# A change to a kernel

A Trainium2 kernel in Tile. Each change is traced through the code before it is run; then its result is given, and at the end why.

## The inputs

From the reference program:

~~~python
kernel_name = 'mk_conv_seq_d2_conv_nchw1024_94f0dd'
~~~

The reference program's inputs, by name, type and shape:

~~~text
x: float32 [4, 1024, 32, 32]
L0_conv_w_qkv: float32 [3072, 1024]
L0_conv_b_qkv: float32 [3072]
L0_conv_q_norm_w: float32 [1024]
L0_conv_k_norm_w: float32 [1024]
L0_conv_w_proj: float32 [1024, 1024]
L0_conv_norm_out_w: float32 [1024]
L1_conv_w1: float32 [256, 1024, 1, 1]
L1_conv_b1: float32 [256]
L1_conv_g1: float32 [256]
L1_conv_be1: float32 [256]
L1_conv_w2: float32 [256, 256, 3, 3]
L1_conv_b2: float32 [256]
L1_conv_g2: float32 [256]
L1_conv_be2: float32 [256]
L1_conv_w3: float32 [1024, 256, 1, 1]
L1_conv_b3: float32 [1024]
L1_conv_g3: float32 [1024]
L1_conv_be3: float32 [1024]
L1_conv_residual_scale: float32 [1]
~~~

## The kernel

This version passes the check below. Parts that the changes do not touch are left out, as marked.

~~~python
from collections import deque
from contextlib import ExitStack
import numpy as np
import concourse.bass as bass
import concourse.tile as tile
from concourse import mybir
from concourse.masks import make_identity
from concourse._compat import with_exitstack
F32 = mybir.dt.float32
AF = mybir.ActivationFunctionType
ALU = mybir.AluOpType
AX = mybir.AxisListType
PSUM = bass.MemoryType.PSUM
DRAM = bass.MemoryType.DRAM
P = 128
B, C, H, W = 4, 1024, 32, 32
N = H * W
NT = C // P
HD = 64
NHP = C // (2 * HD)
CH = 512
NCH = N // CH
# ... lines 23 to 41 left out
NH = NT // 2
NG = NT // 2
QH = P // 4
# ... lines 45 to 47 left out
QT = CH // 2
DEN_MIN, DEN_MAX = 1e-9, 1e15
@with_exitstack
def layers_kernel(ctx, tc, x, wblk, w2, w3, vecs, cos, sin, out):
# ... lines 52 to 54 left out
    program(tc, x, wblk, w2, w3, vecs, cos, sin, out, bad)
    shifted = nc.values_load(bad[0:1, 0:1], min_val=0, max_val=P)
    with tc.If(shifted > 0):
        program(tc, x, wblk, w2, w3, vecs, cos, sin, out, None)
@with_exitstack
def program(ctx, tc, x, wblk, w2, w3, vecs, cos, sin, out, bad):
    nc = tc.nc
    u = "f" if bad is not None else "s"
    ctx.enter_context(tc.manual_schedule(engines={mybir.EngineType.PE, mybir.EngineType.Pool}))
    const = ctx.enter_context(tc.tile_pool(name=f"const{u}", bufs=1))
# ... lines 65 to 69 left out
    halves = const.tile([P, QH], F32, name="halves")
    nc.vector.memset(halves, 0.0)
    nc.vector.memset(halves[: P // 2, : QH // 2], 1.0)
    nc.vector.memset(halves[P // 2 :, QH // 2 :], 1.0)
# ... lines 74 to 109 left out
    h2stats = const.tile([P, NPT, B * NCH, nc.vector.BN_STATS_DIM], F32, name="h2stats")
    h1stats = const.tile([P, NPT, B * NCH, nc.vector.BN_STATS_DIM], F32, name="h1stats")
    wd = dram.tile([4 * NG, len(SUMS), P, NH * P], F32, name=f"wd{u}")
    wd2 = dram.tile([4, len(OUTER), len(SUMS), P, CH], F32, name=f"wd2{u}")
    gd = dram.tile([3, 4, P, CH], F32, name=f"gd{u}")
    u34d = dram.tile([2, 4, P, CH], F32, name=f"u34d{u}")
    dens = dram.tile([P, CH], F32, name=f"dens{u}")
    inv_d = dram.tile([3 * B, N], F32, name=f"inv_d{u}")
    norms_done = list(range(3 * B))
    with tc.tile_pool(name=f"st{u}", bufs=2) as st, ExitStack() as s:
        tp = s.enter_context(tc.tile_pool(name=f"tp{u}", bufs=1))
# ... lines 121 to 128 left out
        cosT = tp.tile([P, N], F32, tag="cos", name="cosT")
        sinT = tp.tile([P, N], F32, tag="sin", name="sinT")
        def load_tables(queue):
            for i in range(2):
                queue.dma_start(sinT[i::2, :], sin[1 - i :: 2, :])
            queue.dma_start(cosT, cos)
        ident = None
        if bad is None:
# ... lines 137 to 139 left out
        half = [slice(c * CH, (c + 1) * CH) for c in range(NCH)]
        psum = {}
        open_pools = ExitStack()
        def psum_for(stage):
            open_pools.close()
            psum.clear()
            sizes = {
                "proj": [("o1", [P, CH], 4), ("o2", [P, CH], 4)],
                "att": [("sc", [P, 2, CH], 3), ("cx", [P, 2, CH], 1)],
            }[stage]
            for name, shape, bufs in sizes:
                pool = open_pools.enter_context(
                    tc.tile_pool(name=f"{name}{u}{nc.next_id()}", bufs=bufs, space=PSUM, reuse_waits="tile")
# ... lines 153 to 157 left out
        def temp(name):
            return tmp.tile([P, CH], F32, tag="tmp", name=name)
# ... lines 160 to 164 left out
        def chunk(name):
            return wring.tile([P, NH, P], F32, tag="w", name=name)
        def flat(t):
            return t.rearrange("p a b -> p (a b)")
        def block(base, f, ih, name):
            t = chunk(f"w_{name}")
            nc.sync.dma_start(flat(t), wblk[base + f][:, ih * NH * P : (ih + 1) * NH * P])
# ... lines 172 to 186 left out
        later, waiting = [], deque()
# ... lines 188 to 192 left out
        def product_done(share=1.0):
            pace["at"] += share
            pace["room"] = min(pace["room"] + share, 1.2)
            due = [s for at, s in sorted(later, key=lambda e: e[0]) if at <= pace["at"]]
            later[:] = [(at, s) for at, s in later if at > pace["at"]]
            for step in due:
                step()
            while waiting and pace["room"] > 0 and not pace["hold"]:
                next_waiting()
# ... lines 202 to 205 left out
        def rest(leave=0):
            while later or len(waiting) > leave:
                product_done()
        def sums(ts, bs, i):
            at, low = slice(i, i + 2), slice(i + NH, i + NH + 2)
# ... lines 211 to 216 left out
        def queue_sums(ts, bs):
            for i in range(0, NH, 2):
                waiting.append((7 * TT, lambda i=i: sums(ts, bs, i)))
        def project(b, base, bs, ts, outs, bias, squares, tag, w1=None):
            right = {
                "A11": lambda i: bs[:, i, half[0]], "A12": lambda i: bs[:, i + NH, half[0]],
                "S2": lambda i: ts[1][:, i, :], "S1": lambda i: ts[0][:, i, :],
                "S3": lambda i: bs[:, i, half[1]], "S4": lambda i: bs[:, i + NH, half[1]],
                "A22": lambda i: ts[2][:, i, :],
            }
            def product(o, w, name, first, last):
                r = right[name]
                for i in range(NH):
                    nc.tensor.matmul(
                        o, w[:, i, :], r(i), start=first and i == 0, stop=last and i == NH - 1,
                        skip_group_check=True,
                    )
            def take(out, o, c):
                if c is None:
# ... lines 236 to 244 left out
            if w1 is None:
                w1 = [block(base, g, ih, f"{tag}_{b}_{g}_{ih}") for ih in range(2) for g in range(NG)]
            w2, mine = {}, {}
            for g in range(NG):
# ... lines 249 to 251 left out
                product_done()
            for g in range(NG):
# ... lines 254 to 258 left out
                product_done()
                if g == 1:
                    w2[0] = operands(base, 0, f"{tag}_{b}_0b")
            for g in range(NG):
# ... lines 263 to 267 left out
                product_done()
# ... lines 269 to 272 left out
                product_done()
# ... lines 274 to 279 left out
                product_done()
# ... lines 281 to 283 left out
                product_done()
# ... lines 285 to 287 left out
                product_done()
        def quarters(of, ob, tb, oq, tq, tokens=False):
            if tokens:
                return of[:, 4 * tb + 2 * tq : 4 * tb + 2 * tq + 2, ob * CH + oq * QT : ob * CH + (oq + 1) * QT]
            return of[:, 4 * ob + 2 * oq : 4 * ob + 2 * oq + 2, tb * CH + tq * QT : tb * CH + (tq + 1) * QT]
        def quarter(t, base, k, oq, iq, queue=nc.sync):
            ob, ih = {"A11": (0, 0), "A12": (0, 1), "A22": (1, 1)}.get(OUTER[k], (None, None))
            if ob is None:
                at = base // NT * NG + 2 * oq
                src = wd[at : at + 2, SUMS.index(OUTER[k]), :, iq * QT : (iq + 1) * QT]
            else:
                at = base + ob * NG + 2 * oq
                src = wblk[at : at + 2][:, :, ih * CH + iq * QT : ih * CH + (iq + 1) * QT]
# ... lines 301 to 313 left out
        def prepare_blocks(base, g, alloc, queue):
            a11, a12, a21, a22 = a = alloc(f"blk_{base}_{g}")
            for i, t in enumerate(a):
                ih = i % 2
                queue.dma_start(t, wblk[base + g + NG * (i // 2)][:, ih * NH * P : (ih + 1) * NH * P])
# ... lines 319 to 356 left out
        def project2(b, which, base, right, room, spare, first, dest, tokens, tag, ready):
# ... lines 358 to 399 left out
            def whole(c, h):
                ob, tb = (int(i) - 1 for i in c)
                if tokens:
                    return dest[:, 4 * tb + 2 * h : 4 * tb + 2 * h + 2, ob * CH : (ob + 1) * CH]
# ... lines 404 to 415 left out
            def start(k):
# ... lines 417 to 420 left out
                product_done(H2)
            def second(k):
# ... lines 423 to 425 left out
                product_done(H2)
# ... lines 427 to 432 left out
            for k in range(len(OUTER)):
# ... lines 434 to 438 left out
                product_done(H2)
# ... lines 440 to 443 left out
                product_done(H2)
# ... lines 445 to 448 left out
                elif ahead:
# ... lines 450 to 453 left out
                product_done(H2)
                if more:
                    second(k + 1)
                elif ahead:
# ... lines 458 to 460 left out
                product_done(H2)
# ... lines 462 to 467 left out
                product_done(H2)
            if tokens:
                while later:
                    product_done(H2)
            pace["hold"] = False
        def qk_proj(b, base, bs, ts, bias, dst, tag, w1=None, two=None, bias_later=False):
# ... lines 474 to 477 left out
            def squares(at, c, bias=None):
                bias = 0.0 if bias is None else bias
# ... lines 480 to 489 left out
            if two is None:
# ... lines 491 to 520 left out
                if k < 2:
                    e[3 - k] = quarters(dest, 0, 1, 1, 1 - k, tokens)
                    return e[0], e[1], e[2], e[3]
                return e[0], e[1], right(k, 0, 1), e[2 + k % 2]
            def spare(k, oq, tq):
                return right(1, k % 2, 1) if (oq, tq) == (0, 1) else right(1, oq, 0)
            return right, room, spare
        def beside(bs, ts, units, odd):
            def room(k):
                at = 8 + 4 * ((k + odd) % 2)
                return units[at : at + 4]
            def spare(k, oq, tq):
                return units[2 * (k % 2)] if (oq, tq) == (0, 1) else units[4 + 2 * oq]
            return operand(bs, ts), room, spare
        def inverse_rms(total, eps, scale, name, then):
            r = temp(f"rms_{name}")[:, :QT]
            row = inv_d[norms_done.pop(0)]
            def root():
                o = bank("o2" if name in ("q_0", "k_0") else "o1", f"ss_{name}")[:, :QT]
                for q in range(4):
                    nc.tensor.matmul(
                        o[q * QH : (q + 1) * QH, :], ones[:, :QH], total[:, q * QT : (q + 1) * QT],
                        start=True, stop=True,
                    )
                nc.scalar.activation(r, o, AF.Sqrt, bias=eps, scale=scale)
                after(0.5, invert)
            def invert():
                spend(3 * TT)
                nc.vector.reciprocal(r, r)
                nc.gpsimd.dma_start(row.rearrange("(q t) -> q t", q=4), r[::QH, :])
                nc.gpsimd.dma_start(total, row.partition_broadcast(P))
                after(2.5, then)
            after(4, root)
        def rope(b, dst, total, eps, scale, w, tag, biased=True):
            def tables():
                for t in (sinT, cosT):
                    nc.vector.tensor_tensor(t, t, total, ALU.mult)
            def turn(f):
                k, other = dst[:, f, :], big_temp(f"{tag}s_{b}_{f}")
                for i, (t, table) in enumerate(((other, sinT), (k, cosT))):
                    if w is not None:
                        nc.vector.scalar_tensor_tensor(t, k, w[i][:, f : f + 1], table, ALU.mult, ALU.mult)
                    elif biased:
                        nc.vector.tensor_tensor(t, k, table, ALU.mult)
                    else:
                        nc.vector.scalar_tensor_tensor(t, k, col("bq", f), table, ALU.add, ALU.mult)
                for i in range(2):
                    nc.gpsimd.dma_start(dst[i::2, f, :], other[1 - i :: 2, :], accum_op=ALU.add)
                if f == NT - 1 and (b, tag) != (B - 1, "k"):
                    load_tables(nc.gpsimd)
                    pace["tables"] = pace["at"] + (4.3 if b == 1 else 3.7)
            def then():
                if pace["at"] < pace["tables"]:
                    after(pace["tables"] - pace["at"], then)
                    return
                waiting.append((4 * TT, tables))
                for f in range(NT):
                    waiting.append((4 * TT, lambda f=f: turn(f)))
            inverse_rms(total, eps, scale, f"{tag}_{b}", then)
        def shifts(q_all, k_all, n, hp, c):
            rows = []
            for j in range(2):
                d = slice(j * HD, (j + 1) * HD)
                row = temp(f"row_{n}_{j}")[0:1, :]
                for t in range(CH // P):
                    sc = bank("sc", f"sm_{n}_{j}_{t}")
                    q = q_all[d, hp, c * CH + t * P : c * CH + (t + 1) * P]
                    for kh in range(N // CH):
                        nc.tensor.matmul(sc[:, kh], q, k_all[d, hp, half[kh]], start=True, stop=True)
                    m = acc.tile([P, 1], F32, tag="m", name=f"m_{n}_{j}_{t}")
                    nc.vector.tensor_reduce(m, sc.rearrange("p a k -> p (a k)"), AX.X, ALU.max, negate=True)
                    o = bank("sc", f"mt_{n}_{j}_{t}")[:, 0]
                    nc.tensor.matmul(o[0:1, :P], m, ident, start=True, stop=True)
                    nc.vector.tensor_copy(row[:, t * P : (t + 1) * P], o[0:1, :P])
                rows.append(row)
            return rows
        def mean_of_v(q_all, c, hp, w, engine=nc.gpsimd):
            cx = q_all[:, hp, half[c]]
            nc.vector.tensor_tensor(cx, cx, w, ALU.mult)
            engine.tensor_scalar(cx, cx, col("bv", hp), None, ALU.add)
# ... lines 601 to 607 stand in the diff
                n = f"{b}_{c}_{hp}"
                rows = shifts(q_all, k_all, n, hp, c) if bad is None else None
                probs = []
                for t in range(N // P):
                    p = probs_[:, t]
                    sc = bank("sc", f"sc_{n}_{t}")
                    for keys in (low, high):
                        for j, d in enumerate((low, high)):
                            nc.tensor.matmul(
                                sc[keys, j], k_all[d, hp, t * P + keys.start : t * P + keys.stop], q_all[d, hp, at],
                                start=True, stop=bad is not None,
                            )
                    if bad is None:
                        for j in range(2):
                            nc.tensor.matmul(sc[:, j], ones[0:1, :], rows[j], start=False, stop=True)
                    nc.scalar.activation(p, sc, AF.Exp)
                    if t == (3 if b == 0 and (c, hp) != (NCH - 1, NHP - 2) else 1) and late:
                        late.pop(0)()
                    if t in (5, 6) and biases:
                        biases.pop(0)()
# ... lines 628 to 637 stand in the diff
                        load_parts()
                    if t == 1:
                        nc.vector.tensor_tensor(d_, probs[0], p, ALU.add)
                    elif t > 1:
                        nc.vector.tensor_tensor(d_, d_, p, ALU.add)
                    probs.append(p)
                if (c, hp) == (NCH - 1, NHP - 1):
                    then()
                o = bank("cx", f"cx_{n}")
                for t in range(N // P):
                    for j in range(2):
                        h0 = (2 * hp + j) * HD
                        for i, keys in enumerate((low, high)):
                            nc.tensor.matmul(
                                o[j * HD : (j + 1) * HD, i], v[keys, t, h0 : h0 + HD], probs[t][keys, j],
                                start=(t == 0), stop=(t == N // P - 1),
                            )
                cx = q_all[:, hp, at]
                nc.scalar.copy(cx, o[:, 0])
                if b == 0 and (c, hp) != (NCH - 1, NHP - 1):
                    other = temp(f"cx_{n}")
                    nc.scalar.copy(other, o[:, 1])
                    nc.gpsimd.dma_start(cx, other, accum_op=ALU.add)
                else:
                    contexts.append((cx, o[:, 1]))
                if contexts and b == 0:
                    add_context(*contexts.pop(0))
                if not fold:
                    sums_.append(d_)
                if hp % 2 == min(b, 1) or c == NCH - 1 and (hp == NHP - 1 or fold_two and hp == NHP - 2):
                    for r in ready:
                        if b > 0:
                            mean_of_v(q_all, *r)
                        elif (c, hp) == (NCH - 1, NHP - 1):
                            mean_of_v(q_all, *r, nc.vector)
                        else:
# ... lines 674 to 680 stand in the diff
                            (c * NHP + hp + 2 - c, lambda n=n, hp=hp, home=home: sum_of_eight(b, c, n, hp, home, ready))
                        )
                if half_done and half_done[0][0] <= c * NHP + hp:
                    half_done.pop(0)[1]()
                if slow:
                    slow.pop(0)()
                if waiting:
                    next_waiting()
                slots = NCH * NHP - 2
                if extra and steps_in_all == 0 and hp > 0:
                    extra.pop(0)()
                for _ in range(len(extra) - -(-steps_in_all * max(slots - 1 - c * NHP - hp, 0) // slots) if steps_in_all else 0):
                    extra.pop(0)()
                if contexts and b > 0:
                    add_context(*contexts.pop(0))
                if eights and eights[0][0] <= c * NHP + hp:
                    eights.pop(0)[1]()
                if hp % 2 == 0 or fold:
                    continue
                if (c, hp) == (NCH - 1, NHP - 1):
                    def last(ds=sums_):
                        last_inverses(b, c, hp, n, sums_of_four(n, ds), ready)
                    if b + 1 < B:
                        after(0.5, last)
                    else:
                        last()
                else:
                    late.append(lambda n=n, hp=hp, ds=sums_: inverses(b, c, hp, n, sums_of_four(n, ds), ready))
                sums_ = []
        def sums_of_four(n, sums_):
            dn = bank("o2", f"dn_{n}") if "o2" in psum else bank("sc", f"dn_{n}")[:, 0]
            for i, d_ in enumerate(sums_):
                for j in range(2):
                    q = slice((2 * i + j) * QH, (2 * i + j + 1) * QH)
                    nc.tensor.matmul(dn[q, :], ones[:, :QH], d_[:, j], start=True, stop=True)
            return dn
        half_done, eights, biases = [], [], []
        def add_context(cx, other):
            nc.vector.tensor_tensor(cx, cx, other, ALU.add)
        def mean_and_bias(q_all, c, hp, w):
            cx = q_all[:, hp, half[c]]
            nc.vector.tensor_tensor(cx, cx, w, ALU.mult)
            biases.append(lambda: nc.scalar.activation(cx, cx, AF.Identity, bias=col("bv", hp)))
        low, high = slice(0, P // 2), slice(P // 2, P)
        def halve(hp, d_, home):
            if hp % 2 == 0:
                nc.gpsimd.dma_start(home[low], home[high], accum_op=ALU.add)
            else:
                nc.gpsimd.dma_start(home[high], d_[high])
                nc.gpsimd.dma_start(home[high], d_[low], accum_op=ALU.add)
# ... lines 731 to 737 stand in the diff
            few, rows = to_few(n, k, 8, r[:: QH // 2, :])
            def invert():
                nc.vector.reciprocal(few, few)
                nc.sync.dma_start(rows, few)
                for i in range(2):
                    at = k + 4 * i
                    spread(c, hp - 2 + 2 * i, n + f"_{i}", ready, [dens[at : at + 2, :], dens[at + 2 : at + 4, :]])
            half_done.append((c * NHP + hp + 3 - c, invert))
        def to_few(n, k, rows_, r):
            nc.sync.dma_start(dens[k : k + rows_, :], r)
            per = rows_ * CH // P
            few = st.tile([P, 8 * CH // P], F32, tag="few", name=f"few_{n}")[:, :per]
            rows = dens[k : k + rows_, :].rearrange("r (a t) -> (r a) t", t=per)
            nc.sync.dma_start(few, rows)
            return few, rows
        def inverses(b, c, hp, n, dn, ready):
            r = temp(f"rec_{n}")
            k = 2 * ((b * NCH + c) * NHP + hp - 1)
            nc.scalar.copy(r, dn)
            few, rows = to_few(n, k, 4, r[::QH, :])
            def invert():
                nc.vector.reciprocal(few, few)
                nc.sync.dma_start(rows, few)
                spread(c, hp, n, ready, [dens[k + j : k + j + 3 : 2, :] for j in range(2)])
            half_done.append((c * NHP + hp + (1.5 if hp < NHP - 3 or c < NCH - 1 else 1) if b == 0 else 0, invert))
        def last_inverses(b, c, hp, n, dn, ready):
            k = 2 * ((b * NCH + c) * NHP + hp - 1)
            r = temp(f"rec_{n}")
            nc.scalar.copy(r, dn)
            nc.vector.reciprocal(r, r)
            nc.gpsimd.dma_start(dens[k : k + 4, :], r[::QH, :])
            spread(c, hp, n, ready, [dens[k + j : k + j + 3 : 2, :] for j in range(2)], nc.gpsimd)
        def spread(c, hp, n, ready, rows, queue=nc.sync):
            w = big_temp(f"inv_{n}")
            for j in range(2):
                queue.dma_start(
                    w[j * HD : (j + 1) * HD, :].rearrange("p (i t) -> p i t", i=2), rows[j].partition_broadcast(HD)
                )
            for i in range(2):
                ready.append((c, hp - 1 + i, w[:, half[i]]))
        def o_norm(b, total, ys):
            def norm(f):
                y = ys[:, f, :]
                nc.vector.scalar_tensor_tensor(y, y, col("ow", f), total, ALU.mult, ALU.mult)
                nc.gpsimd.dma_start(x1d[f, :, b * N : (b + 1) * N], y)
            def then():
                waiting.extend([(2 * TT, lambda f=f: norm(f)) for f in range(NT)])
            inverse_rms(total, eps_rms, 1.0 / C, f"y_{b}", then)
        def last_norm(b, total, ys):
            def norm(f):
                y = ys[:, f, :]
                nc.vector.scalar_tensor_tensor(y, y, col("ow", f), total, ALU.mult, ALU.mult)
                nc.gpsimd.dma_start(y, x[b, f * P : (f + 1) * P, :], accum_op=ALU.add)
                if f == NT - 1:
                    for i in range(NT):
                        nc.gpsimd.dma_start(x1d[i, :, b * N : (b + 1) * N], ys[:, i, :])
            def then():
                waiting.extend([(2 * TT, lambda f=f: norm(f)) for f in range(NT)])
            inverse_rms(total, eps_rms, 1.0 / C, f"y_{b}", then)
        def conv1_weights(name):
            return [[block(W1, f, ih, f"c1_{name}_{f}_{ih}") for ih in range(2)] for f in range(NPT)]
        def conv1(b, f, c, w, ys, then=None):
            o = bank("o2", f"c1_{b}_{c}_{f}")
            for i in range(NT):
                ih, ii = divmod(i, NH)
                nc.tensor.matmul(
                    o, w[f][ih][:, ii, :], ys[:, i, half[c]], start=(i == 0), stop=(i == NT - 1)
                )
                if i == NH - 1:
                    product_done()
            h = temp(f"h1_{b}_{c}_{f}")
            nc.scalar.activation(h, o, AF.Identity, bias=col("b1", f))
            def done():
                keep_h1(b, f, c, h)
                if then is not None:
                    then()
            after(1, done)
            product_done()
        def keep_h1(b, f, c, h):
            nc.vector.bn_stats(h1stats[:, f, b * NCH + c, :], h)
            nc.sync.dma_start(h1d[f, :, b * N + c * CH : b * N + (c + 1) * CH], h)
        def conv1_sums(w):
            (a11, a12), (a21, a22) = w
            s2, s1, s3, s4 = (chunk(f"c1_{o}") for o in SUMS)
            nc.vector.tensor_tensor(s1, a21, a22, ALU.add)
            nc.vector.tensor_tensor(s2, s1, a11, ALU.subtract)
            nc.vector.tensor_tensor(s3, a11, a21, ALU.subtract)
            nc.vector.tensor_tensor(s4, a12, s2, ALU.subtract)
            return s2, s1, s3, s4
        def t_sums(ys, t1, t2, i, steps=range(4)):
            at, low = slice(i, i + 2), slice(i + NH, i + NH + 2)
            b11, b12, b21, b22 = (ys[:, r, h] for r in (at, low) for h in half)
            of = (t1, b12, b11), (t2, b22, t1), (b12, b22, b12), (b21, b21, t2)
            for out, p, q in (of[k] for k in steps):
                nc.vector.tensor_tensor(out, p, q, ALU.subtract)
        mine = {}
        def four(o, wt, rows, first, last):
            for i in range(NH):
                nc.tensor.matmul(
                    o, wt[:, i, :], rows(i), start=first and i == 0, stop=last and i == NH - 1,
                    skip_group_check=True,
                )
        def conv1_first(b, ys, w, between=None):
            o = mine[b] = bank("o1", f"c1_{b}")
            four(o, w[0][0], lambda i: ys[:, i, half[0]], True, False)
            h = temp(f"c11_{b}")
            nc.scalar.copy(h, o)
            product_done()
            if between is not None:
                between()
            o2 = bank("o2", f"c1a_{b}")
            four(o2, w[0][1], lambda i: ys[:, i + NH, half[0]], True, True)
            def done():
# ... lines 851 to 857 stand in the diff
            h12 = temp(f"c12_{b}")
            nc.scalar.copy(h12, o)
            product_done()
            yield
            o2 = bank("o2", f"c1s_{b}")
            four(o2, ss[1], t1, True, False)
            p5 = acc.tile([P, 2, CH], F32, tag="tot", name=f"c1p_{b}")[:, 0] if early else temp(f"c1p_{b}")
            nc.scalar.activation(p5, o2, AF.Identity, bias=col("b1", 1))
            product_done()
            yield
            def third():
                four(o, ss[2], lambda i: ys[:, i, half[1]], False, False)
                h22 = temp(f"c22_{b}")
                nc.scalar.copy(h22, o)
                def done22():
                    nc.vector.tensor_tensor(h22, h22, p5, ALU.add)
                    keep_h1(b, 1, 1, h22)
                after(1, done22)
                product_done()
            def fourth():
                four(o2, ss[3], lambda i: ys[:, i + NH, half[1]], False, True)
                def done12():
                    nc.vector.scalar_tensor_tensor(h12, o2, col("b1", 0), h12, ALU.add, ALU.add)
                    keep_h1(b, 0, 1, h12)
                after(1, done12)
                product_done()
            if early:
                fourth()
                yield
                four(o, ss[2], lambda i: ys[:, i, half[1]], False, True)
                h22 = temp(f"c22_{b}")
                nc.scalar.copy(h22, o)
                def last22():
                    nc.vector.tensor_tensor(p5, h22, p5, ALU.add)
                    keep_h1(b, 1, 1, p5)
                after(1, last22)
                product_done()
                yield
                o3 = bank("o2", f"c1l_{b}")
                four(o3, w[1][1], lambda i: ys[:, i + NH, half[0]], True, True)
                yield
                h21 = temp(f"c21_{b}")
                def last21():
                    nc.vector.scalar_tensor_tensor(h21, o3, col("b1", 1), h22, ALU.add, ALU.add)
                    keep_h1(b, 1, 0, h21)
                after(1, last21)
                product_done()
                return
            for step in (third, fourth):
                step()
                yield
            four(o, w[1][1], lambda i: ys[:, i + NH, half[0]], False, True)
            yield
            h21 = temp(f"c21_{b}")
            nc.scalar.activation(h21, o, AF.Identity, bias=col("b1", 1))
            after(1, lambda: keep_h1(b, 1, 0, h21))
            product_done()
        def norm_of(stats, g, be, name):
            mv = st.tile([P, nc.vector.BN_AGGR_DIM], F32, tag="mv", name=f"mv_{name}")
            nc.vector.bn_aggr(mv, stats.rearrange("p a s -> p (a s)"))
            sc = st.tile([P, 1], F32, tag=f"sc{name[0]}", name=f"sc_{name}")
            nc.scalar.activation(sc, mv[:, 1:2], AF.Sqrt, bias=eps_bn)
            nc.vector.reciprocal(sc, sc)
            nc.vector.tensor_tensor(sc, sc, g, ALU.mult)
            sh = st.tile([P, 1], F32, tag=f"sh{name[0]}", name=f"sh_{name}")
            nc.vector.tensor_tensor(sh, mv[:, 0:1], sc, ALU.mult)
            nc.vector.tensor_tensor(sh, be, sh, ALU.subtract)
            return sc, sh
        def negative_norm(stats, f):
            mv = st.tile([P, nc.vector.BN_AGGR_DIM], F32, tag="mv", name=f"mv_3_{f}")
            nc.vector.bn_aggr(mv, stats.rearrange("p a s -> p (a s)"))
            sc = st.tile([P, 1], F32, tag="sc3", name=f"sc_3_{f}")
            nc.scalar.activation(sc, mv[:, 1:2], AF.Sqrt, bias=eps_bn)
            nc.vector.reciprocal(sc, sc)
            nc.vector.tensor_tensor(sc, sc, ga[:, f : f + 1], ALU.mult)
            sh = st.tile([P, 1], F32, tag="sh3", name=f"sh_3_{f}")
            nc.scalar.activation(sh, sc, AF.Identity, bias=bea[:, f : f + 1], scale=mv[:, 0:1])
            return sc, sh
        uw, later_scales = {}, []
        def filter_sums():
# ... lines 938 to 956 left out
        def filters():
            raw = t_tiles("w2")
            two = [tp.tile([P, 2, CH], F32, tag=n, name=f"u1_{n}") for n in ("cos", "sin")]
# ... lines 960 to 1007 left out
        def t_tiles(b):
            return [tp.tile([P, NH, CH], F32, tag=f"T{i}", name=f"t{i}_{b}") for i in range(3)]
# ... lines 1010 to 1017 left out
        def pieces_of(tile, cols=NCH):
# ... lines 1019 to 1027 left out
            ]
            for which, base in enumerate((WQ, WV, WP, WK))
        }
        def blocks_of(base):
            return [lambda alloc, queue, g=g: prepare_blocks(base, g, alloc, queue) for g in range(NG)]
        vector_and_act = {mybir.EngineType.DVE, mybir.EngineType.Activation}
        regions = ExitStack()
        regions.enter_context(tc.manual_schedule(engines=vector_and_act))
        psum_for("proj")
        xs = {0: x_tile(0)}
        ts = {0: t_tiles(0)}
        w1 = [chunk("w_q_0_0_0")]
        for i in range(NH):
            if i < 2:
                part = slice(0, 1) if i == 0 else slice(1, NH)
                src = wblk[WQ][:, : NH * P].rearrange("p (a b) -> p a b", a=NH)
                nc.sync.dma_start(w1[0][:, part, :], src[:, part, :])
            load_x(0, 0, (i,))
        warm = bank("o2", "warm")
        for _ in range(9):
            nc.tensor.matmul(warm[:, :P], ones, ones, start=True, stop=True)
        w1 += [block(WQ, g, 0, f"q_0_{g}_0") for g in range(1, NG)]
        load_x(0, 0, range(NH, NT))
        w1 += [block(WQ, g, 1, f"q_0_{g}_1") for g in range(NG)]
        load_x(0, 1)
        load_tables(nc.sync)
        queue_sums(ts[0], xs[0])
        room = v_room("rq_0")
        for b in range(B):
            units = units_of(room)
            q_all = kv.tile([P, NT, N], F32, tag="q", name=f"q_{b}")
            two2 = None
            if b > 0:
                two2 = [beside(xs[b], ts[b], units, odd) for odd in (1, 0)]
                two2.append(in_place(xs[b], ts[b], room, True))
                ahead.append(two2[1][:2])
            two = (0, *two2[0], False) if b > 0 else None
            if b == 0:
                unused = kp.tile([P, NT, N], F32, tag="k", name="unused")
                parts = [
                    lambda alloc, queue, g=g: prepare_blocks(WV, g, stay(room, g), queue) for g in range(NG)
                ]
                weight_parts(parts + [parts_of[WV][k] for k in (0, 1, 6)], 8, 2.4, 4, pieces_of(unused))
            elif b == 1:
                weight_parts([parts_of[WK][5]], 13, 0, 4, pieces_of(room[:, : NT // 2, :]))
            tq = qk_proj(b, WQ, xs[b], ts[b], "bq", q_all, "q", w1 if b == 0 else None, two, True)
            rope(b, q_all, tq, eps_q, HD / C, None, "q", b == 0)
            k_all = kp.tile([P, NT, N], F32, tag="k", name=f"k_{b}")
            if b > 0:
                ahead.append(two2[2][:2])
            two = (3, *two2[1], False) if b > 0 else None
            if b == 0:
                for i, k in enumerate((2, 3, 4, 5)):
                    after(1 + 3 * i, prepare_there(1, k, room))
                weight_parts([parts_of[WQ][0]], 14, 0, 4, pieces_of(room[:, : NT // 2, :]))
            tk = qk_proj(b, WK, xs[b], ts[b], "bk", k_all, "k", None, two)
            rope(b, k_all, tk, eps_rms, 1.0 / C, (wqk_other, wqk), "k")
            v = room
            if b == 0:
                two2 = [None, None, in_place(xs[b], ts[b], room, True)]
                weight_parts([parts_of[WQ][k] for k in (6, 2)], 13.5, 5, 4, pieces_of(ts[b][1], 1))
            project2(b, 1, WV, *two2[2], b == 0, v, True, "v", lambda c: None)
            rest(leave=4 if b > 0 else 2)
            psum_for("att")
            todo = []
            if b == 0:
                todo = blocks_of(WP) + [parts_of[WP][k] for k in (0, 1, 6, 2, 3, 4, 5)]
                todo += [parts_of[WQ][k] for k in (1, 3, 4, 5)] + [parts_of[WK][k] for k in (0, 1, 6, 2, 3, 4)]
            made = []
            def load_parts():
                while todo and len(made) < 2:
                    made.append(todo.pop(0)(pieces, nc.sync))
            extra = [lambda: made.pop(0)()] * len(todo)
            load_parts()
            late, ready, steps_in_all = [], [], len(extra)
            def add_residual(f, b=b - 1):
                nc.gpsimd.dma_start(
                    x1d[f, :, b * N : (b + 1) * N], x[b, f * P : (f + 1) * P, :], accum_op=ALU.add
                )
            slow = [lambda: None] * 3 + [lambda f=f: add_residual(f) for f in range(NT)] if b > 0 else []
# ... lines 1108 to 1118 stand in the diff
                two += [2, *in_place(q_all, tc_, yt[b], False), False]
                for part in range(2):
                    inner_sums(two[1], two[2], 0, part)
            for c in range(NCH):
                if b == B - 1:
                    extra = filters() if c == NCH - 1 else filter_sums()
                attention(
                    b, c, q_all, k_all, v, probs_, late, ready, extra, slow, steps_in_all, load_parts, fold[c], then, own
                )
            psum_for("proj")
            room = v_room(f"to_{b}")
            tc_ += [
                room[:, 2 * i : 2 * i + 2, :].rearrange("p a (c t) -> p (a c) t", c=NCH) for i in range(3)
            ]
            def means(q_all=q_all, ready=ready):
                for r in ready:
                    mean_of_v(q_all, *r, nc.vector)
            after(1, lambda q=q_all, t=tc_: sums(t, q, 0))
            after(3, means)
            after(4, lambda q=q_all, t=tc_: sums(t, q, 2))
            if b + 1 < B:
                xs[b + 1] = x_tile(b + 1)
                ts[b + 1] = t_tiles(b + 1)
                rows = (0, 1, 4, 5, 2, 3, 6, 7)
                for j in range(NT):
                    for c in range(NCH):
                        after(
                            3 + 1.5 * j + 0.75 * c,
                            lambda b=b, i=rows[j], c=c: load_x(b + 1, c, (i,), nc.scalar),
                        )
                for i in range(0, NH, 2):
                    def queue(b=b, i=i):
                        waiting.append((7 * TT, lambda: sums(ts[b + 1], xs[b + 1], i)))
                    after(3 + 1.5 * (2 * i + 3) + 2, queue)
            else:
                back = {1: x_tile(b + 1)}
                for j, i in enumerate((0, 1, 4, 5, 2, 3, 6, 7)):
                    after(5 + 1.5 * j, lambda i=i: read_back(1, (i,), nc.scalar))
                t1 = room[:, 3 * NT // 4 :, :].rearrange("p a (c t) -> p (a c) t", c=NCH)
                t2 = {}
                def first_sums(i):
                    t2[i] = big_temp(f"t2_1_{i}").rearrange("p (a t) -> p a t", a=2)
                    t_sums(back[1], t1[:, i : i + 2, :], t2[i], i, range(3))
                for i in range(0, NH, 2):
                    after(15 + 3 * i, lambda i=i: waiting.append((5 * TT, lambda: first_sums(i))))
            if b + 1 < B:
                ahead.append(beside(xs[b + 1], ts[b + 1], units_of(room), 1)[:2])
            ty = qk_proj(b, WP, q_all, tc_, None, yt[b], "y", None, two)
            if b + 1 < B:
                o_norm(b, ty, yt[b])
            else:
                last_norm(b, ty, yt[b])
        w = conv1_weights("last")
        if bad is not None:
            dt = temp("dens_in")
            nc.sync.dma_start(dt, dens)
        back[2] = kv.tile([P, NT, N], F32, tag="q", name="back")
        read_back(2)
        back[0] = v_room("back")
        read_back(0)
        ss = conv1_sums(w)
        conv1_first(1, back[1], w)
        for i in range(0, NH, 2):
            t_sums(back[1], None, t2[i], i, range(3, 4))
        room1, sums2 = t1, t2
        rows1, rows2 = (lambda i: room1[:, i, :]), (lambda i: sums2[i // 2 * 2][:, i % 2, :])
        last_steps, new = {}, {}
        def first_sums_of(b):
            for i in range(0, NH, 2):
                new[b, i] = big_temp(f"t2_{b}_{i}").rearrange("p (a t) -> p a t", a=2)
                t_sums(back[b], back[b][:, i : i + 2, half[0]], new[b, i], i, (0, 1))
        def go_on(b, n, early=True):
            if b not in last_steps:
                if early:
                    r1, r2 = (lambda i: back[b][:, i, half[0]]), (lambda i: new[b, i // 2 * 2][:, i % 2, :])
                else:
                    r1, r2 = rows1, rows2
                last_steps[b] = conv1_rest(b, back[b], w, ss, r1, r2, early)
            for _ in range(n):
                next(last_steps[b], None)
        go_on(1, 2, False)
        conv1_first(2, back[2], w, lambda: first_sums_of(2))
        for i in range(0, NH, 2):
            t_sums(back[2], None, new[2, i], i, (3,))
        if bad is not None:
# ... lines 1204 to 1210 left out
        if bad is not None:
# ... lines 1212 to 1233 left out
        for i in range(0, NH, 2):
# ... lines 1235 to 1237 left out
        product_done()
# ... lines 1239 to 1252 left out
        if bad is None:
# ... lines 1254 to 1361 left out
        def products(k, which, i, als=range(2)):
            p, g, f = k
            if k not in banks:
                banks[k] = ps.tile([P, 2, CH], F32, tag="mm", name="c2_" + "_".join(map(str, k)))
# ... lines 1366 to 1375 left out
        homes = {}
        def x1_home(f):
            if f % 3 not in homes:
                tags = (("V10", "V11"), ("T0", "T1"), ("T2", "cos", "sin"))[f % 3]
                homes[f % 3] = []
                for tag in tags:
                    pool, n = vp if tag[0] == "V" else tp, 2 if tag[0] in "TV" else 1
                    t = pool.tile([P, n, N], F32, tag=tag, name=f"x1_{f}_{tag}")
                    homes[f % 3] += [t[:, i] for i in range(n)]
            return homes[f % 3]
# ... lines 1386 to 1418 left out
        def outputs(p, g, f):
# ... lines 1420 to 1424 left out
            if g == 0:
                sd = sums2[p, f] = acc.tile([P, 2, CH], F32, tag="tot", name=f"sd_{p}_{f}")
# ... lines 1427 to 1461 left out
        def statistics(f):
            for s_ in range(2):
                for c in range(NCH):
# ... lines 1465 to 1584 left out
        w3t = [vp.tile([P, NT // NH, NH, P], F32, tag=f"V0{k}", name=f"w3t_{k}") for k in range(NPT)]
# ... lines 1586 to 1609 left out
        for f in range(NT):
            stats = st.tile([P, B * NCH, nc.vector.BN_STATS_DIM], F32, tag="s3", name=f"s3_{f}")
            os = [ps.tile([P, CH], F32, tag="mm", name=f"c3_{f}_{i}") for i in range(B * NCH)]
            order = [(i, k) for i in range(B * NCH) for k in range(NPT)]
            if f == 0:
                order = [(i, k) for k in range(NPT) for i in range(B * NCH)]
            for i, k in order:
                b, c = divmod(i, NCH)
                nc.tensor.matmul(
                    os[i], w3t[k][:, f // NH, f % NH, :], h2[b, k][:, half[c]],
# ... lines 1620 to 1624 left out
                last = (f, i) == (NT - 1, B * NCH - 1)
# ... lines 1626 to 1643 left out
def _rope_tables():
# ... lines 1645 to 1659 left out
    cos = np.cos(ang).astype(np.float32).T[pair]
    sin = np.sin(ang).astype(np.float32).T[pair] * sign[:, None]
    return np.ascontiguousarray(cos), np.ascontiguousarray(sin)
# ... lines 1663 to 1665 left out
def kernel(**inputs):
# ... lines 1667 to 1680 left out
    cos, sin = _rope_tables()
    given = {
# ... lines 1683 to 1689 left out
        "cos": cos,
        "sin": sin,
# ... lines 1692 to 1703 left out
~~~

## The check

Each version is built for the chip and then run in the instruction-level simulator with its race detector on. The run must end, and the outputs must be finite and agree with the reference within bounds. A version can fail by a data race, a semaphore race, a deadlock, NaN or inf, wrong values, a read of memory that it has not written, or a refusal by the build. The simulator fills memory that was never written with NaN and refuses most reads of bytes that still belong to an earlier tile. Tile gives a tile its slot at its first write; tiles of one tag take their slots in the order in which the code first writes them, while other ready work may be reordered; a deadlock over slots is found when the kernel is built.

## Change 1, to the kernel above

~~~diff
--- before.py
+++ after.py
@@ -601,7 +601,7 @@
         def attention(b, c, q_all, k_all, v, probs_, late, ready, extra, slow, steps_in_all, load_parts, fold, then, own):
             at = half[c]
             sums_, contexts = [], []
-            fold_two = 0 < b < B - 1
+            fold_two = True
             homes = fold
             for hp in range(NHP):
                 fold = homes if homes and hp // 4 < len(homes) else None
@@ -628,10 +628,10 @@
                     if b == 0 and t == 2 and half_done and half_done[0][0] < c * NHP + hp:
                         half_done.pop(0)[1]()
                     if t == 1:
-                        if b == 0:
-                            d_ = own[hp % 4 // 2][:, hp % 2 * 2 : hp % 2 * 2 + 2, :]
+                        if own and c == NCH - 1 and hp in (4, 5):
+                            d_ = own[hp % 2]
                         elif fold and hp % 2 == 0:
-                            d_ = fold[hp // 4][:, hp % 4 // 2 * 2 : hp % 4 // 2 * 2 + 2, :]
+                            d_ = fold[hp // 4][hp % 4 // 2]
                         else:
                             d_ = acc.tile([P, 2, CH], F32, tag="tot", name=f"den_{n}")
                     if t == 3:
@@ -674,7 +674,7 @@
                             mean_and_bias(q_all, *r)
                     ready.clear()
                 if fold:
-                    halve(hp, d_, fold[hp // 4][:, hp % 4 // 2 * 2 : hp % 4 // 2 * 2 + 2, :])
+                    halve(hp, d_, fold[hp // 4][hp % 4 // 2])
                     if hp % 4 == 3:
                         home = fold[hp // 4]
                         eights.append(
@@ -731,7 +731,7 @@
         def sum_of_eight(b, c, n, hp, home, ready):
             dn = bank("sc", f"dn_{n}")[:, 0]
             for i in range(4):
-                nc.tensor.matmul(dn[i * QH : (i + 1) * QH, :], halves, home[:, i, :], start=True, stop=True)
+                nc.tensor.matmul(dn[i * QH : (i + 1) * QH, :], halves, home[i // 2][:, i % 2, :], start=True, stop=True)
             r = temp(f"rec_{n}")
             nc.scalar.copy(r, dn)
             k = 2 * ((b * NCH + c) * NHP + hp - 3)
@@ -851,7 +851,8 @@
                 nc.vector.scalar_tensor_tensor(h, o2, col("b1", 0), h, ALU.add, ALU.add)
                 keep_h1(b, 0, 0, h)
             after(1, done)
-            product_done(2 if between is None else 1)
+            for share in (1, 1, 0.5) if between is None else (1,):
+                product_done(share)
         def conv1_rest(b, ys, w, ss, t1, t2, early=False):
             o = mine[b]
             four(o, ss[0], t2, False, False)
@@ -1108,11 +1109,12 @@
             probs_ = xp.tile([P, N // P, 2, CH], F32, tag="x", name=f"p_{b}")
             fold = [None, None]
             own = None
-            if b == 0:
-                own = [tp.tile([P, NH, CH], F32, tag=t, name=f"den_{b}_{t}") for t in ("T0", "T2")]
-            if b > 0:
-                fold[0] = homes = [tp.tile([P, NH, CH], F32, tag=t, name=f"den_{b}_{t}") for t in ("T0", "T2")]
-                fold[1] = homes[:1] if b + 1 < B else None
+            homes = [tp.tile([P, NH, CH], F32, tag=t, name=f"den_{b}_{t}") for t in ("T0", "T2")]
+            fold[0] = homes = [[t[:, i : i + 2, :] for i in (0, 2)] for t in homes]
+            fold[1] = homes[:1]
+            own = homes[1] if b == 0 else None
+            if b == B - 1:
+                fold[1] = [[tp.tile([P, 2, CH], F32, tag=t, name=f"den_{t}") for t in ("cos", "sin")]]
             tc_, two = [], []
             def then(b=b, q_all=q_all, tc_=tc_, two=two):
                 yt[b] = kp.tile([P, NT, N], F32, tag="k", name=f"y_{b}")
~~~

### Trace

1. The hunks in order.
 - `fold_two = True`: the extra consumption of `ready` at c=1, hp=6 now applies to every b.
 - `d_` choice: for b=0 the all-`own` path goes. `own[hp % 2]` serves only c=1, hp 4 and 5; other even folded hp write `fold[hp // 4][hp % 4 // 2]`; the rest take `acc` tag "tot".
 - `halve(...)` takes the same indexing.
 - `sum_of_eight` reads `home[i // 2][:, i % 2, :]`.
 - `conv1_first`: shares 1, 1, 0.5 in place of 2.
 - Homes: T0 and T2 for every b, `fold[1] = homes[:1]`. For b=3 `fold[1]` is two new `tp` tiles [P, 2, CH] under tags "cos" and "sin".

2. Shapes. Each home is now a list of `t[:, i : i + 2, :]` for i in (0, 2), each [128, 2, 512]. hp=0 gives `fold[0][0]`, columns 0:2; hp=2 gives `fold[0][1]`, columns 2:4; hp=4 gives `fold[1][0]`; hp=7 pairs with hp=6 on `fold[1][1]`. In `sum_of_eight` i=0,1 reads the first view and i=2,3 the second, so the four operands equal the old `home[:, i, :]`. Each is [128, 512] against `halves` [128, 32], with output rows i*32 in one bank. Legal for TensorE, and the values agree.

3. Who writes those bytes? For even hp, `d_` is the home, written by the t=1 add. `halve` adds `home[high]` into `home[low]`. For odd hp, `d_` is a "tot" tile; `home[high]` is overwritten by `d_[high]`, then `d_[low]` is added. All are gpsimd DMAs with tracked dependencies, and the Trainium skill's DMA page requires a completion wait between such accesses; Tile emits those waits from the overlap of the accesses. The accumulate is issued from GpSimd, as that page requires. The even-hp DMA has distinct source and destination partitions. Closed for coverage: both halves of all four slices are written before the matmul.

4. b=0 now folds. Does each reciprocal reach `ready` in time? c=0, hp=3 appends an eight at 5, and its matmul runs at hp=5. `half_done` gets 6, popped at hp=6. c=0, hp=7 gives 9, at c=1, hp=1; its `invert` has 10, popped at c=1, hp=2. c=1, hp=3 gives 8+3+2-1=12, run at hp=4; `invert` has 8+3+3-1=13, popped at hp=5. The four entries it puts in `ready` are consumed at hp=6. c=1, hp=5 queues `inverses` in `late`; it runs at hp=6, t=1, with threshold 14, and pops at hp=6; `ready` is consumed at hp=7. The last pair goes through `after(0.5, last)` and `means` at 3. Every (c, hp) is normalised once.

5. DRAM rows. c=0, hp=3, b=0: k=2*(0+0)=0, rows 0 to 7. hp=7: k=8, rows 8 to 15. c=1, hp=3: 16 to 23. c=1, hp=5: k=2*(8+5-1)=24, rows 24 to 27; hp=7: 28 to 31. No overlap, and b=3's last set ends at row 127 of `dens` with 128 rows. The later read `dma_start(dt, dens)` finds all rows written: b=3, c=1, hp=3 gives k=2*56=112, rows 112 to 119, then 120 to 123 and 124 to 127.

6. `own` reuse. At b=0, T2 holds c=0, hp 4 to 7 until the matmul at c=1, hp=1. `own[0]` is written at c=1, hp=4. It is the same tile, so the write waits for earlier readers, and these precede it in code order. The read comes from `sums_of_four` at hp=6, t=1. No second tile of T2 is written in between in the printed lines.

7. "tot" slots at b=0. The depth of `acc` is left out. Odd folded hp take one, released by their two DMAs. At c=1, hp 6 and 7 take two. For hp=6 the `late` pop stands at t=1, ahead of the allocation, and hp 4 and 5 use `own`, so b=0 asks for no more than b=1 and b=2, which already fold with hp 4 to 7 of c=1 on "tot". For b=3, c=1, hp 0 to 3 now ask less than before, since the even ones leave "tot". Closed.

8. `ready` at b=3. Consumption at c=1 is now hp=1,3,5,6,7. The `invert` with threshold 13 pops at the end of hp=5 and fills four entries, each `big_temp` shared by two. hp=6 drains them, before the `spread` of hp 4 and 5 puts in two more, drained at hp=7. This is the b=1 and b=2 pattern.

9. New tiles "cos" and "sin", `bufs=1`. First question: is `cosT` free? At b=3 the condition `(b, tag) != (B - 1, "k")` blocks another `load_tables`. `rest(leave=4)` leaves at most four `turn` steps, and `next_waiting` runs once per hp, so they are issued in c=0, hp 0 to 3. The first write of den_cos is at c=1, hp=0, t=1; of den_sin at hp=2. The old tiles' readers all precede. Size: [P, 2, CH] is 4 KiB, equal to [P, N], so the slots do not grow.

10. Second question: `filters()` makes `u1_*` tiles with the same tags. Its tile() calls come before c=1's attention, but slots go at first write. den_cos and den_sin are last read in the eight at threshold 12, c=1, hp=4, after that iteration's `extra.pop`. With `steps_in_all == 0` the filter steps run at hp=1, 2, 3, 4 before that read, and at hp=5 after it. A u1 write in one of the first four steps, on an in-order engine also needed for that home, could be a slot cycle. The steps at lines 960 to 1007 are left out, so the position of the first u1 write is not shown. What is shown: `raw` takes T0, T1, T2, which must first be loaded, and T2 is itself held to c=1, hp=1, so u1 sums cannot be early for free. Open.

11. T0 for b=3: the c=0 home is read at hp=5 of c=0, and c=1 folds into neither T0 nor T2, since `fold[1]` is replaced. `raw` in T0 is safe; T2 is held to hp=1 as before.

12. `conv1_first`: total advance 2.5 against 2. `done` at +1 runs in the first or second call. `t2[i]` for i=0 and 2 is needed right after; more advance only makes it surer. The `later` steps run in order of `at`. Finite slots of `temp` are not shown, but one queued step runs earlier, not later. Closed.

13. Weighing. Indices, rows, coverage and `ready` timing hold for all b. The riskiest access is the write of den_cos and den_sin beside `u1_*`. The printed lines free `cosT` in time, and the `extra.pop` pacing leaves one step after the last read; only a u1 write in steps one to four would deadlock, and no printed line shows one. The forecast is a pass, with deadlock as the main alternative.

Verdict before the run: it passes the check (chance of passing: 66 in 100).

### Result

The version deadlocked.

~~~text
DeadlockException: Deadlock detected!
Tile q_1_3927 (needed by I-3948, InstTensorCopy from kernel.py::420) is waiting for a slot of tag 'q' of pool 'kvf' (bufs=1); all of that tag's slots are held by q_0_208.
Tile w_q_1_1_3_3982 (needed by I-3989, InstDMACopy from kernel.py::366) is waiting for a slot of tag 'w' of pool 'wringf' (bufs=8); all of that tag's slots are held by w_q_1_0_2_3931, w_q_1_0_3_3932, w_q_1_0_4_3933, w_q_1_0_5_3934, w_q_1_0_6_3935, w_q_1_1_0_3979, w_q_1_1_1_3980, w_q_1_1_2_3981.
If the tiles on a line above must be live at the same time, raise bufs= for their tag or give some of them another tag.
  line 1702, in kernel: with tile.TileContext(nc) as tc:
~~~

## Trying a fix

The first line says that `q_1`, first written by I-3948 at line 420, waits for the one slot of "q", held by `q_0`; the second says that `w_q_1_1_3` waits behind eight chunks, likely a consequence. At b=0, `mean_and_bias` defers a ScalarE write of `q_0` in `biases`, which drains two entries per hp. `fold_two = True` adds nothing at b=0, whose even hp already drain `ready`. Setting `fold[0]` and `fold[1]` for b=0 sets the fault off: the `invert` for c=1, hp 0 to 3 delivers four entries after hp=5. hp=6 defers all four past its own t=5 and t=6; hp=7 pops two. Two survive into b=1's attention, behind the write of `q_1`. A repair must finish them within b=0. Earlier fours have two hp to drain, so only hp=6 needs `mean_of_v`.

~~~diff
--- before.py
+++ after.py
@@ -669,5 +669,5 @@
                         if b > 0:
                             mean_of_v(q_all, *r)
-                        elif (c, hp) == (NCH - 1, NHP - 1):
+                        elif c == NCH - 1 and hp >= NHP - 2:
                             mean_of_v(q_all, *r, nc.vector)
                         else:
~~~

At c=1, hp=6 of b=0 the four multiplies and bias adds now run on VectorE at once, and `biases` is empty after hp=6: the four entries from c=1, hp=4 go two at hp=5 and two at hp=6. `q_0` then has no access left for b=1, and the values stay the same. No tile is added. The main risk is a second slot cycle that this one hid, above all `u1_*` against the "cos" and "sin" homes at b=3. Chance of passing: 77 in 100.

The patched version passed the check.

The pass confirms that no deferred bias step outlives b=0, and the feared slot cycle beside "cos" and "sin" did not appear; the patched version was not run on a chip. The patch cures the fault. It keeps all of the change and gives up only the deferral to ScalarE for four slices, whose bias adds now run on VectorE at hp=6.

## Why change 1 failed

The rule: a tile keeps its slot until the last access that the code makes to it, so every deferred step that touches the tile of a `bufs=1` tag, and that runs on the same `manual_schedule` engine as the first write of the next tile of that tag, has to be popped before that write. It comes from the slot rule and the count in the code. Before the change, `inverses` delivered entries in pairs, and the two pops at hp=7 cleared the pair deferred at hp=6.

On a chip. The build stops while the instructions are being ordered, so no program exists and nothing reaches a chip.

The trace in hindsight. Step 4 went wrong. It counted correctly that "The four entries it puts in `ready` are consumed at hp=6", then closed with "Every (c, hp) is normalised once". It took consumption of `ready` as the end of the work and did not follow `biases`, although `if t in (5, 6) and biases:` and `biases.append(...)` are printed.

Step 8 traced the `ready` pattern at b=3, where `mean_of_v` adds the bias immediately. Its comparison with b=1 and b=2 therefore says nothing about b=0, the only batch that defers the bias, and one whose groups grew from two to four.

Step 13 named deadlock as the alternative, but its claim that "only a u1 write in steps one to four would deadlock" is false: it tied the risk to `u1_*` beside "cos" and "sin" and left out the slot of "q". The message names neither tag, and the patched version passed with those homes unchanged.

To carry over. When a change makes entries arrive in larger groups, follow every list those entries pass through and count appends against the pops left before the loop ends. A closure left over keeps its tile's slot held into the next batch.
